# A change to a kernel

A Trainium2 kernel in Tile for eight cores. Each change is traced through the code before it is run; then its result is given, and at the end why.

## The inputs

From the reference program:

~~~python
kernel_name = 'mk_macaron_d1_jaxref_r8_71a774'
~~~

The reference program's inputs, by name, type and shape, before any split over the cores:

~~~text
L0_attn_x: bfloat16 [2, 2048, 256]
L0_attn_conv_w: bfloat16 [3, 256, 192]
L0_attn_conv_b: bfloat16 [192]
L0_attn_wq: bfloat16 [64, 8, 64]
L0_attn_bq: bfloat16 [8, 64]
L0_attn_wk: bfloat16 [64, 8, 64]
L0_attn_bk: bfloat16 [8, 64]
L0_attn_wv: bfloat16 [64, 8, 64]
L0_attn_bv: bfloat16 [8, 64]
L0_attn_wo: bfloat16 [8, 64, 64]
L0_attn_bo: bfloat16 [64]
L0_attn_proj_w: bfloat16 [64, 256]
L0_attn_proj_b: bfloat16 [256]
L0_ffn_gate_up_proj: bfloat16 [8, 352, 256]
L0_ffn_down_proj: bfloat16 [8, 256, 176]
L0_ffn_router_w: bfloat16 [8, 256]
~~~

## The kernel

This version passes the check below.

~~~python
import numpy as np
import concourse.bass as bass
import concourse.tile as tile
from concourse import mybir
BF = mybir.dt.bfloat16
FH = mybir.dt.float16
F32 = mybir.dt.float32
ACTF = mybir.ActivationFunctionType
ALU = mybir.AluOpType
AX = mybir.AxisListType
GROUPS = [list(range(8))]
def input_shard_spec():
    return {"L0_attn_x": ("core_a", ("core_b", "hbm"), None)}
def kernel(tc, ins, outs):
    nc = tc.nc
    V, S, G, T, DS = nc.vector, nc.scalar, nc.gpsimd, nc.tensor, nc.sync
    ins = {k: v[tuple(slice(None) for _ in v.shape)] for k, v in ins.items()}
    x = ins["L0_attn_x"]
    out = outs[0][:, :, :]
    with tc.sbuf_pool(name="const", bufs=1) as cp, \
            tc.sbuf_pool(name="work", bufs=2) as wp, \
            tc.psum_pool(name="ps", bufs=1) as pp:
        def ps(shape, dt, *_):
            n = int(np.prod(shape[1:]))
            t = pp.tile([128, 512 if dt == F32 else 1024], dt, tag="r", bufs=8, name="ps")
            v = t[0:shape[0], 0:n]
            if len(shape) == 3:
                v = v.rearrange("p (a b) -> p a b", a=shape[1])
            elif len(shape) == 4:
                v = v.rearrange("p (a b c) -> p a b c", a=shape[1], b=shape[2])
            return v
        wz = cp.tile([128, 512], BF, name="wz")
        V.memset(wz[:], 0.0)
        def ident(dt, name):
            t = cp.tile([128, 128], dt, name=name)
            G.memset(t[:], 0.0)
            G.affine_select(out=t[:], in_=t[:], compare_op=ALU.not_equal, fill=1.0, base=0,
                            pattern=[[-1, 128]], channel_multiplier=1)
            return t
        idb = ident(BF, "idb")
        idh = ident(FH, "idh")
        tb = cp.tile([128, 1], F32, name="tb")
        V.memset(tb[:], 0.0)
        S.activation(out=tb[:], in_=tb[:], func=ACTF.Silu)
        mh = cp.tile([128, 2], F32, name="mh")
        V.memset(mh[:], -0.5)
        xv = x.rearrange("a (t p) d -> p (a t) d", p=128)
        xs = [None] * 4
        xh = []
        for half in (1, 0):
            t = cp.tile([128, 2, 256], BF, name="xs%d" % half)
            (DS if half else S).dma_start(out=t[:], in_=xv[:, half * 2:half * 2 + 2, :])
            xs[half * 2], xs[half * 2 + 1] = t[:, 0, :], t[:, 1, :]
        gsrc = ins["L0_ffn_gate_up_proj"].rearrange("e r d -> (e r d)").rearrange("(s p f) -> p s f", s=2, p=128)
        wn = []
        JC = [(0, 3), (3, 6), (6, 9), (9, 11)]
        def load_wn(c):
            a, b = JC[c]
            t = cp.tile([128, 2, (b - a) * 256], BF, name="wn%d" % c)
            (DS, S)[c % 2].dma_start(out=t[:], in_=gsrc[:, :, a * 256:b * 256])
            wn.append(t)
        load_wn(0)
        rwn = cp.tile([8, 256], BF, name="rwn")
        S.dma_start(out=rwn[:], in_=ins["L0_ffn_router_w"])
        load_wn(1)
        wqkv = cp.tile([64, 3, 512], BF, name="wqkv")
        won = cp.tile([128, 4, 64], BF, name="won")
        pw = cp.tile([64, 256], BF, name="pw")
        for i, n in enumerate(("wq", "wk", "wv")):
            DS.dma_start(out=wqkv[:, i, :], in_=ins["L0_attn_" + n].rearrange("d h k -> d (h k)"))
        load_wn(2)
        load_wn(3)
        S.dma_start(out=won[:], in_=ins["L0_attn_wo"].rearrange("h k o -> (h k) o").rearrange("(c p) o -> p c o", p=128))
        S.dma_start(out=pw[:], in_=ins["L0_attn_proj_w"])
        dn = []
        for dt in range(2):
            t = cp.tile([128, 8, 176], BF, name="dn%d" % dt)
            DS.dma_start(out=t[:], in_=ins["L0_ffn_down_proj"][:, dt * 128:(dt + 1) * 128, :].rearrange("e p h -> p e h"))
            dn.append(t[:].rearrange("p e h -> p (e h)"))
        cw = cp.tile([128, 3, 2, 192], BF, name="cw")
        for t in range(3):
            DS.dma_start(out=cw[:, t, :, :],
                         in_=ins["L0_attn_conv_w"][t, :, :].rearrange("(k p) c -> p k c", p=128))
        bqv = cp.tile([128, 2, 4], BF, name="bqv")
        cb = cp.tile([128, 2], BF, name="cb")
        bo = cp.tile([64, 1], BF, name="bo")
        pbn = cp.tile([1, 256], BF, name="pbn")
        with nc.allow_non_contiguous_dma(reason="small bias columns"):
            DS.dma_start(out=bqv[:, 0, :], in_=ins["L0_attn_bq"].rearrange("h k -> (h k)").rearrange("(c p) -> p c", p=128))
            DS.dma_start(out=bqv[:, 1, :], in_=ins["L0_attn_bv"].rearrange("h k -> (h k)").rearrange("(c p) -> p c", p=128))
            cbs = ins["L0_attn_conv_b"]
            DS.dma_start(out=cb[0:64, 0:1], in_=cbs[64:128].unsqueeze(1))
            DS.dma_start(out=cb[64:128, 0:1], in_=cbs[64:128].unsqueeze(1))
            DS.dma_start(out=cb[0:64, 1:2], in_=cbs[0:64].unsqueeze(1))
            DS.dma_start(out=cb[64:128, 1:2], in_=cbs[128:192].unsqueeze(1))
            DS.dma_start(out=bo[:], in_=ins["L0_attn_bo"].unsqueeze(1))
            DS.dma_start(out=pbn[:], in_=ins["L0_attn_proj_b"].unsqueeze(0))
        pid = DS.partition_id()
        selt = np.zeros((8, 8), np.float32)
        for r in range(8):
            if r % 4:
                selt[r, r - 1] = 1.0
        seld = nc.inline_tensor(selt, name="halo_sel")
        hsel = cp.tile([128, 8], F32, name="hsel")
        DS.dma_start(out=hsel[:], in_=seld[bass.ds(pid, 1), :].partition_broadcast(128))
        pwm = ps([128, 512], F32, "t", 2)
        for i in range(6):
            T.matmul(pwm[:], lhsT=wz[:, 0:128], rhs=wz[:], start=True, stop=True)
        def ln_stats(src, tag):
            n = len(src)
            st = wp.tile([128, n, 6], F32, tag="st" + tag, name="st", bufs=3)
            mv = wp.tile([128, n, 2], F32, tag="mv" + tag, name="mv", bufs=3)
            for t in range(n):
                V.bn_stats(out=st[:, t, :], in_=src[t])
                V.bn_aggr(out=mv[:, t, :], in_=st[:, t, :])
            ve = wp.tile([128, n], F32, tag="ve" + tag, name="ve", bufs=3)
            V.tensor_scalar(out=ve[:], in0=mv[:, :, 1], scalar1=1e-5, scalar2=None, op0=ALU.add)
            rs = wp.tile([128, n], F32, tag="rs" + tag, name="rs", bufs=3)
            G.tensor_tensor(out=rs[:], in0=ve[:], in1=mh[:, 0:n], op=ALU.pow)
            return mv, rs
        def norm(src, mv, rs, t, tag):
            h = wp.tile([128, 256], FH, tag="h" + tag, name="h", bufs=3)
            V.tensor_scalar(out=h[:], in0=src, scalar1=mv[:, t, 0:1], scalar2=rs[:, t:t + 1],
                            op0=ALU.subtract, op1=ALU.mult)
            return h
        def transpose_h(h):
            pt = ps([128, 2, 128], FH, "t", 2)
            for k in range(2):
                T.transpose(pt[:, k, :], h[:, k * 128:(k + 1) * 128], idh[:])
            return pt
        h1T = [cp.tile([128, 2, 128], FH, name="h1T%d" % i) for i in range(4)]
        xT = cp.tile([128, 2, 512], BF, name="xT")
        lnx = [None, None]
        def ln_x(half):
            lnx[half] = ln_stats([xs[half * 2], xs[half * 2 + 1]], "a%d" % half)
            for c in (1, 0):
                pt = transpose_h(norm(xs[half * 2 + c], lnx[half][0], lnx[half][1], c, "a"))
                S.copy(out=h1T[half * 2 + c][:], in_=pt[:])
        selT = cp.tile([8, 8, 16], FH, name="selT")
        G.memset(selT[:], 0.0)
        G.affine_select(out=selT[:], in_=selT[:], compare_op=ALU.not_equal, fill=1.0, base=0,
                        pattern=[[-1, 8], [0, 16]], channel_multiplier=1)
        onesb = cp.tile([128, 128], BF, name="onesb")
        V.memset(onesb[:], 1.0)
        wT = [cp.tile([128, 2, 2, 128], BF, name="wT%d" % j) for j in range(11)]
        dT = [cp.tile([128, min(4, 11 - j), 256], BF, name="dT%d" % j) for j in (0, 4, 8)]
        def wt_transpose(j):
            pt = ps([128, 2, 2, 128], BF, "t", 2)
            w = wn[j // 3]
            o = (j % 3) * 256
            for k in range(2):
                for s in range(2):
                    T.transpose(pt[:, k, s, :], w[:, s, o + k * 128:o + (k + 1) * 128], idb[:])
            src = pt[:].rearrange("p k s (e g q) -> p g (k s e) q", g=2, q=16)
            dst = wT[j][:].rearrange("p g k (e q) -> p g (k e) q", q=16)
            if j % 2:
                S.copy(out=dst, in_=src)
            else:
                V.tensor_copy(out=dst, in_=src)
        def dn_transpose(i):
            n = min(4, 11 - i * 4)
            pt = ps([128, n, 2, 128], BF, "t", 2)
            for jj in range(n):
                for dt in range(2):
                    T.transpose(pt[:, jj, dt, :], dn[dt][:, bass.DynSlice(i * 4 + jj, 128, 11)], idb[:])
            (S.copy if i % 2 else V.tensor_copy)(
                out=dT[i][:].rearrange("p j d -> p (j d)"), in_=pt[:].rearrange("p j t d -> p (j t d)"))
        def router(lg, n, tag):
            m8 = wp.tile([128, n, 8], F32, tag="m8" + tag, name="m8")
            for t in range(n):
                V.max(out=m8[:, t, :], in_=lg[:, t, :])
            df = wp.tile([128, n], F32, tag="df" + tag, name="df")
            V.tensor_tensor(out=df[:], in0=m8[:, :, 0], in1=m8[:, :, 1], op=ALU.subtract)
            th = wp.tile([128, n], F32, tag="th" + tag, name="th")
            S.activation(out=th[:], in_=df[:], func=ACTF.Tanh, scale=0.5)
            hi = wp.tile([128, n], F32, tag="hi" + tag, name="hi")
            V.tensor_scalar(out=hi[:], in0=th[:], scalar1=0.5, scalar2=None, op0=ALU.mult)
            lo = wp.tile([128, n], F32, tag="lo" + tag, name="lo")
            V.tensor_scalar(out=lo[:], in0=th[:], scalar1=-0.25, scalar2=0.25, op0=ALU.mult, op1=ALU.add)
            bc = lambda a: a.unsqueeze(2).broadcast_to([128, n, 8])
            g1 = wp.tile([128, n, 8], F32, tag="g1" + tag, name="g1")
            V.tensor_tensor(out=g1[:], in0=lg[:], in1=bc(m8[:, :, 0]), op=ALU.is_ge)
            g2 = wp.tile([128, n, 8], F32, tag="g2" + tag, name="g2")
            V.tensor_tensor(out=g2[:], in0=lg[:], in1=bc(m8[:, :, 1]), op=ALU.is_ge)
            V.tensor_tensor(out=g1[:], in0=g1[:], in1=bc(hi[:]), op=ALU.mult)
            V.tensor_tensor(out=g1[:], in0=g1[:], in1=bc(lo[:]), op=ALU.add)
            cwt = wp.tile([128, n, 8], FH, tag="cwt" + tag, name="cwt")
            V.tensor_tensor(out=cwt[:], in0=g1[:], in1=g2[:], op=ALU.mult)
            pt = ps([8, n, 128], FH, "t", 2)
            for t in range(n):
                T.transpose(pt[:, t, :], cwt[:, t, :], idh[:])
            cT = wp.tile([8, n * 128], FH, tag="cT" + tag, name="cT")
            V.tensor_copy(out=cT[:], in_=pt[:].rearrange("e t p -> e (t p)"))
            px = ps([128, n * 128], F32, "t", 2)
            T.matmul(px[:], lhsT=selT[:].rearrange("e a b -> e (a b)"), rhs=cT[:], start=True, stop=True)
            cwx = wp.tile([128, n * 128], FH, tag="cwx" + tag, name="cwx")
            S.copy(out=cwx[:], in_=px[:])
            return cwx
        JG = [(0, 4), (4, 8), (8, 11)]
        def gate_up(hT, cwx, act, silus):
            for gi, (j0, j1) in enumerate(JG):
                n = j1 - j0
                pg = ps([128, n, 128], F32)
                pu = ps([128, n, 128], F32)
                for pt, g in ((pg, 0), (pu, 1)):
                    for j in range(j0, j1):
                        for k in range(2):
                            T.matmul(pt[:, j - j0, :], lhsT=wT[j][:, g, k, :], rhs=hT[:, k, :],
                                     start=(k == 0), stop=(k == 1))
                sg = wp.tile([128, 4, 128], FH, tag="sg", name="sg", bufs=4)
                silus.append(S.activation(out=sg[:, 0:n, :], in_=pg[:], func=ACTF.Silu))
                su = wp.tile([128, 4, 128], FH, tag="su", name="su", bufs=9)
                V.tensor_tensor(out=su[:, 0:n, :], in0=sg[:, 0:n, :], in1=pu[:], op=ALU.mult)
                a = wp.tile([128, 4, 128], FH, tag="act%d" % gi, name="act", bufs=3)
                (G if gi == 1 else V).tensor_tensor(out=a[:, 0:n, :], in0=su[:, 0:n, :],
                                                    in1=cwx.unsqueeze(1).broadcast_to([128, n, 128]), op=ALU.mult)
                act.append(a)
                yield
        def down(act):
            pd = ps([128, 256], F32)
            for j in range(11):
                T.matmul(pd[:], lhsT=act[j // 4][:, j % 4, :], rhs=dT[j // 4][:, j % 4, :],
                         start=(j == 0), stop=(j == 10))
            return pd
        rwT = cp.tile([128, 2, 8], BF, name="rwT")
        def first_router():
            pt = ps([128, 2, 8], BF, "t", 2)
            for k in range(2):
                T.transpose(pt[:, k, :], rwn[:, k * 128:(k + 1) * 128], idb[0:8, 0:8])
            V.tensor_copy(out=rwT[:], in_=pt[:])
            for k in range(2):
                pt = ps([128, 512], BF, "t", 2)
                for t in range(4):
                    T.transpose(pt[:, t * 128:(t + 1) * 128], xs[t][:, k * 128:(k + 1) * 128], idb[:])
                S.copy(out=xT[:, k, :], in_=pt[:])
            yield
            pl = ps([128, 5, 8], F32, "t", 2)
            for k in range(2):
                T.matmul(pl[:, 4, :], lhsT=onesb[:], rhs=rwT[:, k, :], start=(k == 0), stop=(k == 1))
            for t in range(4):
                for k in range(2):
                    T.matmul(pl[:, t, :], lhsT=xT[:, k, t * 128:(t + 1) * 128], rhs=rwT[:, k, :],
                             start=(k == 0), stop=(k == 1))
            csw = cp.tile([128, 8], F32, name="csw")
            V.tensor_copy(out=csw[:], in_=pl[:, 4, :])
            lg = wp.tile([128, 4, 8], F32, name="lg")
            for hh in range(2):
                sl = slice(hh * 2, hh * 2 + 2)
                mv, rs = lnx[hh]
                V.tensor_tensor(out=lg[:, sl, :], in0=mv[:, :, 0:1].broadcast_to([128, 2, 8]),
                                in1=csw[:].unsqueeze(1).broadcast_to([128, 2, 8]), op=ALU.mult)
                V.tensor_tensor(out=lg[:, sl, :], in0=pl[:, sl, :], in1=lg[:, sl, :], op=ALU.subtract)
                V.tensor_tensor(out=lg[:, sl, :], in0=lg[:, sl, :], in1=rs[:].unsqueeze(2).broadcast_to([128, 2, 8]), op=ALU.mult)
            yield
            cwx1.append(router(lg, 4, "a"))
        wqT = cp.tile([128, 4, 128], BF, name="wqT")
        wkT = cp.tile([128, 4, 2, 64], BF, name="wkT")
        wvT = cp.tile([128, 4, 2, 64], BF, name="wvT")
        am = cp.tile([128, 4, 128], FH, name="am")
        ub = cp.tile([128, 4], F32, name="ub")
        wop = cp.tile([128, 4, 256], FH, name="wop")
        bm = cp.tile([128, 4, 256], FH, name="bm")
        cst = cp.tile([128, 256], F32, name="cst")
        cbf = cp.tile([128, 2], F32, name="cbf")
        cwa = cp.tile([128, 3, 2, 2, 2, 64], BF, name="cwa")
        kbd = [cp.tile([128, 2, 128], FH, name="kbd%d" % b) for b in range(4)]
        vb = [cp.tile([128, 65], FH, name="vb%d" % b) for b in range(4)]
        mq = cp.tile([128, 128], BF, name="mq")
        ms = cp.tile([128, 128], BF, name="ms")
        def attn_consts():
            for t in (wqT, wkT, wvT):
                G.memset(t[:], 0.0)
            for b in range(4):
                G.memset(kbd[b][:], 0.0)
                G.memset(vb[b][:, 64:65], 1.0)
            G.memset(mq[:], 0.0)
            G.affine_select(out=mq[:], in_=mq[:], compare_op=ALU.is_ge, fill=-1e9, base=0,
                            pattern=[[-1, 128]], channel_multiplier=1)
            G.memset(ms[:], 0.0)
            G.affine_select(out=ms[:], in_=ms[:], compare_op=ALU.is_ge, fill=-1e9, base=0,
                            pattern=[[1, 128]], channel_multiplier=-1)
        def attn_fold():
            for i, dst in ((0, wqT), (1, wkT), (2, wvT)):
                pt = ps([128, 4, 64], BF, "t", 2)
                for c in range(4):
                    T.transpose(pt[:, c, :], wqkv[:, i, c * 128:(c + 1) * 128], idb[0:64, 0:64])
                if i == 0:
                    V.tensor_copy(out=dst[:, :, 0:64], in_=pt[:])
                else:
                    V.tensor_copy(out=dst[0:64, :, 0, :], in_=pt[0:64, :, :])
                    V.tensor_copy(out=dst[64:128, :, 1, :], in_=pt[64:128, :, :])
            pt = ps([64, 4, 128], BF, "t", 2)
            for c in range(4):
                T.transpose(pt[:, c, :], won[:, c, :], idb[:])
            woT = cp.tile([64, 4, 128], BF, name="woT")
            S.copy(out=woT[:], in_=pt[:])
            pa = ps([128, 4, 128], F32, "t", 2)
            for c in range(4):
                T.matmul(pa[:, c, :], lhsT=wqT[:, c, :], rhs=wkT[:, c, :, :].rearrange("p a b -> p (a b)"),
                         start=True, stop=True)
            S.activation(out=am[:], in_=pa[:], func=ACTF.Copy, scale=0.125)
            for hh in range(2):
                pt = ps([128, 2, 256], F32, "t", 2)
                for c in range(2):
                    T.matmul(pt[:, c, :], lhsT=woT[:, hh * 2 + c, :], rhs=pw[:], start=True, stop=True)
                S.copy(out=wop[:, hh * 2:hh * 2 + 2, :], in_=pt[:])
            for hh in range(2):
                pt = ps([128, 2, 256], F32, "t", 2)
                for c in range(2):
                    T.matmul(pt[:, c, :], lhsT=wvT[:, hh * 2 + c, :, :].rearrange("p a b -> p (a b)"),
                             rhs=wop[:, hh * 2 + c, :], start=True, stop=True)
                S.copy(out=bm[:, hh * 2:hh * 2 + 2, :], in_=pt[:])
        def attn_bias():
            pu_ = ps([128, 4], F32, "t", 2)
            for c in range(4):
                T.matmul(pu_[:, c:c + 1], lhsT=wkT[:, c, :, :].rearrange("p a b -> p (a b)"), rhs=bqv[:, 0, c:c + 1],
                         start=True, stop=True)
            V.tensor_scalar(out=ub[:], in0=pu_[:], scalar1=0.125, scalar2=None, op0=ALU.mult)
            pc = ps([128, 256], F32, "t", 2)
            for c in range(4):
                T.matmul(pc[:], lhsT=bqv[:, 1, c:c + 1].broadcast_to([128, 128]), rhs=wop[:, c, :],
                         start=(c == 0), stop=False)
            T.matmul(pc[:], lhsT=bo[:].broadcast_to([64, 128]), rhs=pw[:], start=False, stop=False)
            T.matmul(pc[:], lhsT=onesb[0:1, :], rhs=pbn[:], start=False, stop=True)
            S.copy(out=cst[:], in_=pc[:])
            G.tensor_copy(out=cbf[:], in_=cb[:])
            G.tensor_copy(out=cwa[:, :, :, 0, 0, :], in_=cw[:, :, :, 64:128])
            G.tensor_copy(out=cwa[:, :, :, 0, 1, :], in_=cw[:, :, :, 64:128])
            G.tensor_copy(out=cwa[:, :, :, 1, 0, :], in_=cw[:, :, :, 0:64])
            G.tensor_copy(out=cwa[:, :, :, 1, 1, :], in_=cw[:, :, :, 128:192])
        x1 = [cp.tile([128, 256], F32, name="x1_%d" % b) for b in range(4)]
        xr = [cp.tile([128, 256], F32, name="xr_%d" % b) for b in range(4)]
        x2 = [cp.tile([128, 256], F32, name="x2_%d" % b) for b in range(4)]
        h2T = [cp.tile([128, 2, 130], FH, name="h2T%d" % b) for b in range(4)]
        h3T = [cp.tile([128, 2, 128], FH, name="h3T%d" % b) for b in range(4)]
        ob = [cp.tile([128, 256], BF, name="ob%d" % b) for b in range(4)]
        hall = cp.tile([128, 8, 4], FH, name="hall")
        hm = cp.tile([128, 4], FH, name="hm")
        oall = [cp.tile([128, 8, 256], BF, name="oall%d" % b) for b in range(4)]
        sil1, sil2, cwx1 = [], [], []
        def ffn1(b, after_down=None):
            act = []
            yield from gate_up(h1T[b], cwx1[0][:, b * 128:(b + 1) * 128], act, sil1)
            pd = down(act)
            V.tensor_tensor(out=x1[b][:], in0=pd[:], in1=xs[b], op=ALU.add)
            G.tensor_tensor(out=xr[b][:], in0=x1[b][:], in1=cst[:], op=ALU.add)
            yield
            mv, rs = ln_stats([x1[b][:]], "b")
            h = norm(x1[b][:], mv, rs, 0, "b")
            yield
            pt = transpose_h(h)
            S.copy(out=h2T[b][:, :, 2:130], in_=pt[:])
            if b == 3:
                V.tensor_copy(out=hm[:].rearrange("p (k t) -> p k t", k=2), in_=pt[:, :, 126:128])
            else:
                V.tensor_copy(out=h2T[b + 1][:, :, 0:2], in_=pt[:, :, 126:128])
            yield
        exps = []
        def attention(b):
            pk = ps([128, 2, 128], F32, "t", 2)
            for m in (1, 0):
                i = 0
                for t in range(3):
                    for k in range(2):
                        T.matmul(pk[:, m, :], lhsT=cwa[:, t, k, m, :, :].rearrange("p a b -> p (a b)"),
                                 rhs=h2T[b][:, k, t:t + 128], start=(i == 0), stop=(i == 5))
                        i += 1
            qv = wp.tile([128, 128], FH, tag="qv", name="qv", bufs=4)
            V.tensor_scalar(out=qv[:], in0=pk[:, 1, :], scalar1=cbf[:, 1:2], scalar2=None, op0=ALU.add)
            for par in range(2):
                sl = slice(par * 64, par * 64 + 64)
                S.activation(out=kbd[b][sl, par, :], in_=pk[sl, 0, :], func=ACTF.Identity, bias=cbf[sl, 0:1])
            yield
            pq = ps([128, 4, 128], F32, "t", 2)
            for c in range(4):
                T.matmul(pq[:, c, :], lhsT=am[:, c, :], rhs=qv[:], start=True, stop=True)
            qt = wp.tile([128, 4, 128], FH, tag="qt", name="qt", bufs=4)
            V.tensor_tensor(out=qt[:], in0=pq[:], in1=ub[:].unsqueeze(2).broadcast_to([128, 4, 128]), op=ALU.add)
            yield
            mn = wp.tile([128, 4, 2], FH, tag="mn", name="mn", bufs=4)
            for hh in range(2):
                p1 = ps([128, 2, 2, 128], F32, "g", 2)
                T.matmul(p1[:].rearrange("p a b s -> p (a b) s"), lhsT=idb[:], rhs=mq[:].unsqueeze(1).broadcast_to([128, 4, 128]),
                         start=True, stop=False)
                for c in range(2):
                    T.matmul(p1[:, c, :, :].rearrange("p a s -> p (a s)"), lhsT=qt[:, hh * 2 + c, :],
                             rhs=kbd[b][:].rearrange("p a s -> p (a s)"), start=False, stop=(c == 1))
                V.tensor_reduce(out=mn[:, hh * 2:hh * 2 + 2, :], in_=p1[:], axis=AX.X, op=ALU.max, negate=True)
            pv = ps([128, 128], FH, "t", 2)
            T.transpose(pv[:], qv[:], idh[:])
            S.copy(out=vb[b][:, 0:64], in_=pv[:, 64:128])
            yield
            cx = wp.tile([128, 4, 2, 64], FH, tag="cx", name="cx", bufs=4)
            for par in range(2):
                p2 = ps([128, 4, 128], F32, "u", 2)
                T.matmul(p2[:], lhsT=idb[:], rhs=ms[:].unsqueeze(1).broadcast_to([128, 4, 128]), start=True, stop=False)
                T.matmul(p2[:], lhsT=kbd[b][:, par, :], rhs=qt[:].rearrange("p c q -> p (c q)"), start=False, stop=False)
                for c in range(4):
                    T.matmul(p2[:, c, :], lhsT=mn[:, c, par:par + 1].broadcast_to([128, 128]), rhs=idh[:],
                             start=False, stop=(c == 3))
                pr = wp.tile([128, 4, 128], BF, tag="P%d" % par, name="P", bufs=4)
                if par:
                    yield
                exps.append(S.activation(out=pr[:], in_=p2[:], func=ACTF.Exp))
                pcx = ps([128, 4, 65], F32, "d", 2)
                for c in range(4):
                    T.matmul(pcx[:, c, :], lhsT=pr[:, c, :], rhs=vb[b][:], start=True, stop=True)
                rd = wp.tile([128, 4], F32, tag="rd", name="rd", bufs=4)
                V.reciprocal(out=rd[:], in_=pcx[:, :, 64])
                V.tensor_tensor(out=cx[:, :, par, :], in0=pcx[:, :, 0:64], in1=rd[:].unsqueeze(2).broadcast_to([128, 4, 64]), op=ALU.mult)
            yield
            pt = ps([128, 4, 128], FH, "t", 2)
            for c in range(4):
                T.transpose(pt[:, c, :], cx[:, c, :, :].rearrange("p a d -> p (a d)"), idh[:])
            cxT = wp.tile([128, 4, 128], FH, tag="cxT", name="cxT", bufs=4)
            S.copy(out=cxT[:], in_=pt[:])
            yield
            po = ps([128, 256], F32, "d", 2)
            for c in range(4):
                T.matmul(po[:], lhsT=cxT[:, c, :], rhs=bm[:, c, :], start=(c == 0), stop=(c == 3))
            V.tensor_tensor(out=x2[b][:], in0=po[:], in1=xr[b][:], op=ALU.add)
            yield
            mv, rs = ln_stats([x2[b][:]], "c")
            h = norm(x2[b][:], mv, rs, 0, "c")
            yield
            pt = transpose_h(h)
            S.copy(out=h3T[b][:], in_=pt[:])
            yield
        def ffn2(b):
            pl2 = ps([128, 1, 8], F32)
            for k in range(2):
                T.matmul(pl2[:, 0, :], lhsT=h3T[b][:, k, :], rhs=rwT[:, k, :], start=(k == 0), stop=(k == 1))
            lg2 = wp.tile([128, 1, 8], F32, tag="lg2", name="lg2")
            V.tensor_copy(out=lg2[:], in_=pl2[:])
            cwx = router(lg2, 1, "b")
            act = []
            yield
            yield from gate_up(h3T[b], cwx[:], act, sil2)
            pd = down(act)
            V.tensor_tensor(out=ob[b][:], in0=pd[:], in1=x2[b][:], op=ALU.add)
            inc = cc.remote_dma_broadcast_einops(oall[b][:], ob[b][:], remote_sem=cc.sems[b], repeat="R p f -> S p R f")
            cc.wait_inc(cc.sems[b], inc, acquire=[oall[b][:]])
            DS.dma_start(out=of[:, b, :, :], in_=oall[b][:])
            yield
        def nosync(after, before, why):
            tc.add_manual_dep(after.ins, before.ins.name,
                              mybir.DependencyInfo(mybir.DependencyClass.NoSync, mybir.DependencyReason.DATA), reason=why)
        of = out.rearrange("a t d -> (a t) d").rearrange("(r b p) d -> p b r d", r=8, p=128)
        def run(*gens):
            gens = list(gens)
            while gens:
                for g in list(gens):
                    if next(g, gens) is gens:
                        gens.remove(g)
        def step(g, n=1):
            for _ in range(n):
                next(g, None)
        with tc.collective(replica_groups=GROUPS, shared_outs=[hall[:]] + [o[:] for o in oall], sems=5) as cc:
            ln_x(1)
            wt_transpose(0)
            r1 = first_router()
            step(r1)
            for j in range(1, 4):
                wt_transpose(j)
            ln_x(0)
            step(r1, 2)
            step(r1)
            f3, f2 = ffn1(3), ffn1(2)
            attn_consts()
            step(f3)
            for j in range(4, 8):
                wt_transpose(j)
            step(f3)
            for j in range(8, 11):
                wt_transpose(j)
            step(f3)
            step(f2, 3)
            for i in range(3):
                dn_transpose(i)
            attn_fold()
            attn_bias()
            run(f3)
            inc = cc.remote_dma_broadcast_einops(hall[:], hm[:], remote_sem=cc.sems[4], repeat="R p f -> S p R f")
            cc.wait_inc(cc.sems[4], inc, acquire=[hall[:]])
            run(f2, ffn1(1))
            f0, a3 = ffn1(0), attention(3)
            step(f0, 3)
            a2 = attention(2)
            run(f0, a3, a2)
            hw_ = cp.tile([128, 8, 4], F32, name="hw_")
            V.tensor_tensor(out=hw_[:], in0=hall[:], in1=hsel[:].unsqueeze(2).broadcast_to([128, 8, 4]), op=ALU.mult)
            with nc.allow_low_precision(reason="one nonzero term"):
                V.tensor_reduce(out=h2T[0][:, :, 0:2], in_=hw_[:].rearrange("p r (k t) -> p k t r", k=2), axis=AX.X, op=ALU.add)
            run(attention(1), attention(0))
            run(ffn2(3))
            run(ffn2(2))
            run(ffn2(1))
            run(ffn2(0))
            nosync(exps[0], sil1[-1], "exp table after silu")
            for e in exps:
                nosync(sil2[0], e, "silu table after exp")
~~~

## The check

Each version is built for the chip and then run in the instruction-level simulator with its race detector on. The run must end, and the outputs must be finite and agree with the reference within bounds. A version can fail by a data race, a semaphore race, a deadlock, NaN or inf, wrong values, a read of memory that it has not written, or a refusal by the build. The simulator fills memory that was never written with NaN and refuses most reads of bytes that still belong to an earlier tile. Tile gives a tile its slot at its first write; tiles of one tag take their slots in the order in which the code first writes them, while other ready work may be reordered; a deadlock over slots is found when the kernel is built.

## Change 1, to the kernel above

~~~diff
--- before.py
+++ after.py
@@ -108,18 +108,18 @@
             T.matmul(pwm[:], lhsT=wz[:, 0:128], rhs=wz[:], start=True, stop=True)
         def ln_stats(src, tag):
             n = len(src)
-            st = wp.tile([128, n, 6], F32, tag="st" + tag, name="st", bufs=3)
-            mv = wp.tile([128, n, 2], F32, tag="mv" + tag, name="mv", bufs=3)
+            st = wp.tile([128, n, 6], F32, tag="st" + tag, name="st", bufs=4)
+            mv = wp.tile([128, n, 2], F32, tag="mv" + tag, name="mv", bufs=4)
             for t in range(n):
                 V.bn_stats(out=st[:, t, :], in_=src[t])
                 V.bn_aggr(out=mv[:, t, :], in_=st[:, t, :])
-            ve = wp.tile([128, n], F32, tag="ve" + tag, name="ve", bufs=3)
-            V.tensor_scalar(out=ve[:], in0=mv[:, :, 1], scalar1=1e-5, scalar2=None, op0=ALU.add)
-            rs = wp.tile([128, n], F32, tag="rs" + tag, name="rs", bufs=3)
+            rs = wp.tile([128, n], F32, tag="rs" + tag, name="rs", bufs=4)
+            ve = wp.tile([128, n], F32, tag="ve" + tag, name="ve", bufs=4)
+            G.tensor_scalar(out=ve[:], in0=mv[:, :, 1], scalar1=1e-5, scalar2=None, op0=ALU.add)
             G.tensor_tensor(out=rs[:], in0=ve[:], in1=mh[:, 0:n], op=ALU.pow)
             return mv, rs
         def norm(src, mv, rs, t, tag):
-            h = wp.tile([128, 256], FH, tag="h" + tag, name="h", bufs=3)
+            h = wp.tile([128, 256], FH, tag="h" + tag, name="h", bufs=4)
             V.tensor_scalar(out=h[:], in0=src, scalar1=mv[:, t, 0:1], scalar2=rs[:, t:t + 1],
                             op0=ALU.subtract, op1=ALU.mult)
             return h
@@ -133,9 +133,13 @@
         lnx = [None, None]
         def ln_x(half):
             lnx[half] = ln_stats([xs[half * 2], xs[half * 2 + 1]], "a%d" % half)
+            yield
+            h = [norm(xs[half * 2 + c], lnx[half][0], lnx[half][1], c, "a") for c in (1, 0)]
+            yield
             for c in (1, 0):
-                pt = transpose_h(norm(xs[half * 2 + c], lnx[half][0], lnx[half][1], c, "a"))
+                pt = transpose_h(h[1 - c])
                 S.copy(out=h1T[half * 2 + c][:], in_=pt[:])
+                yield
         selT = cp.tile([8, 8, 16], FH, name="selT")
         G.memset(selT[:], 0.0)
         G.affine_select(out=selT[:], in_=selT[:], compare_op=ALU.not_equal, fill=1.0, base=0,
@@ -165,7 +169,7 @@
                     T.transpose(pt[:, jj, dt, :], dn[dt][:, bass.DynSlice(i * 4 + jj, 128, 11)], idb[:])
             (S.copy if i % 2 else V.tensor_copy)(
                 out=dT[i][:].rearrange("p j d -> p (j d)"), in_=pt[:].rearrange("p j t d -> p (j t d)"))
-        def router(lg, n, tag):
+        def router(lg, n, tag, res):
             m8 = wp.tile([128, n, 8], F32, tag="m8" + tag, name="m8")
             for t in range(n):
                 V.max(out=m8[:, t, :], in_=lg[:, t, :])
@@ -186,18 +190,20 @@
             V.tensor_tensor(out=g1[:], in0=g1[:], in1=bc(lo[:]), op=ALU.add)
             cwt = wp.tile([128, n, 8], FH, tag="cwt" + tag, name="cwt")
             V.tensor_tensor(out=cwt[:], in0=g1[:], in1=g2[:], op=ALU.mult)
+            yield
             pt = ps([8, n, 128], FH, "t", 2)
             for t in range(n):
                 T.transpose(pt[:, t, :], cwt[:, t, :], idh[:])
             cT = wp.tile([8, n * 128], FH, tag="cT" + tag, name="cT")
             V.tensor_copy(out=cT[:], in_=pt[:].rearrange("e t p -> e (t p)"))
+            yield
             px = ps([128, n * 128], F32, "t", 2)
             T.matmul(px[:], lhsT=selT[:].rearrange("e a b -> e (a b)"), rhs=cT[:], start=True, stop=True)
             cwx = wp.tile([128, n * 128], FH, tag="cwx" + tag, name="cwx")
             S.copy(out=cwx[:], in_=px[:])
-            return cwx
+            res.append(cwx)
         JG = [(0, 4), (4, 8), (8, 11)]
-        def gate_up(hT, cwx, act, silus):
+        def gate_up(hT, su, silus):
             for gi, (j0, j1) in enumerate(JG):
                 n = j1 - j0
                 pg = ps([128, n, 128], F32)
@@ -209,13 +215,19 @@
                                      start=(k == 0), stop=(k == 1))
                 sg = wp.tile([128, 4, 128], FH, tag="sg", name="sg", bufs=4)
                 silus.append(S.activation(out=sg[:, 0:n, :], in_=pg[:], func=ACTF.Silu))
-                su = wp.tile([128, 4, 128], FH, tag="su", name="su", bufs=9)
-                V.tensor_tensor(out=su[:, 0:n, :], in0=sg[:, 0:n, :], in1=pu[:], op=ALU.mult)
+                t = wp.tile([128, 4, 128], FH, tag="su%d" % gi, name="su", bufs=4)
+                V.tensor_tensor(out=t[:, 0:n, :], in0=sg[:, 0:n, :], in1=pu[:], op=ALU.mult)
+                su.append(t)
+                yield
+        def combine(su, cwx):
+            act = []
+            for gi, (j0, j1) in enumerate(JG):
+                n = j1 - j0
                 a = wp.tile([128, 4, 128], FH, tag="act%d" % gi, name="act", bufs=3)
-                (G if gi == 1 else V).tensor_tensor(out=a[:, 0:n, :], in0=su[:, 0:n, :],
+                (G if gi == 0 else V).tensor_tensor(out=a[:, 0:n, :], in0=su[gi][:, 0:n, :],
                                                     in1=cwx.unsqueeze(1).broadcast_to([128, n, 128]), op=ALU.mult)
                 act.append(a)
-                yield
+            return act
         def down(act):
             pd = ps([128, 256], F32)
             for j in range(11):
@@ -252,7 +264,8 @@
                 V.tensor_tensor(out=lg[:, sl, :], in0=pl[:, sl, :], in1=lg[:, sl, :], op=ALU.subtract)
                 V.tensor_tensor(out=lg[:, sl, :], in0=lg[:, sl, :], in1=rs[:].unsqueeze(2).broadcast_to([128, 2, 8]), op=ALU.mult)
             yield
-            cwx1.append(router(lg, 4, "a"))
+            yield from router(lg, 4, "a", cwx1)
+            yield
         wqT = cp.tile([128, 4, 128], BF, name="wqT")
         wkT = cp.tile([128, 4, 2, 64], BF, name="wkT")
         wvT = cp.tile([128, 4, 2, 64], BF, name="wvT")
@@ -289,33 +302,38 @@
                 else:
                     V.tensor_copy(out=dst[0:64, :, 0, :], in_=pt[0:64, :, :])
                     V.tensor_copy(out=dst[64:128, :, 1, :], in_=pt[64:128, :, :])
+                yield
             pt = ps([64, 4, 128], BF, "t", 2)
             for c in range(4):
                 T.transpose(pt[:, c, :], won[:, c, :], idb[:])
             woT = cp.tile([64, 4, 128], BF, name="woT")
             S.copy(out=woT[:], in_=pt[:])
+            yield
             pa = ps([128, 4, 128], F32, "t", 2)
             for c in range(4):
                 T.matmul(pa[:, c, :], lhsT=wqT[:, c, :], rhs=wkT[:, c, :, :].rearrange("p a b -> p (a b)"),
                          start=True, stop=True)
             S.activation(out=am[:], in_=pa[:], func=ACTF.Copy, scale=0.125)
+            yield
             for hh in range(2):
                 pt = ps([128, 2, 256], F32, "t", 2)
                 for c in range(2):
                     T.matmul(pt[:, c, :], lhsT=woT[:, hh * 2 + c, :], rhs=pw[:], start=True, stop=True)
                 S.copy(out=wop[:, hh * 2:hh * 2 + 2, :], in_=pt[:])
+            yield
             for hh in range(2):
                 pt = ps([128, 2, 256], F32, "t", 2)
                 for c in range(2):
                     T.matmul(pt[:, c, :], lhsT=wvT[:, hh * 2 + c, :, :].rearrange("p a b -> p (a b)"),
                              rhs=wop[:, hh * 2 + c, :], start=True, stop=True)
                 S.copy(out=bm[:, hh * 2:hh * 2 + 2, :], in_=pt[:])
-        def attn_bias():
+            yield
             pu_ = ps([128, 4], F32, "t", 2)
             for c in range(4):
                 T.matmul(pu_[:, c:c + 1], lhsT=wkT[:, c, :, :].rearrange("p a b -> p (a b)"), rhs=bqv[:, 0, c:c + 1],
                          start=True, stop=True)
             V.tensor_scalar(out=ub[:], in0=pu_[:], scalar1=0.125, scalar2=None, op0=ALU.mult)
+            yield
             pc = ps([128, 256], F32, "t", 2)
             for c in range(4):
                 T.matmul(pc[:], lhsT=bqv[:, 1, c:c + 1].broadcast_to([128, 128]), rhs=wop[:, c, :],
@@ -328,6 +346,7 @@
             G.tensor_copy(out=cwa[:, :, :, 0, 1, :], in_=cw[:, :, :, 64:128])
             G.tensor_copy(out=cwa[:, :, :, 1, 0, :], in_=cw[:, :, :, 0:64])
             G.tensor_copy(out=cwa[:, :, :, 1, 1, :], in_=cw[:, :, :, 128:192])
+            yield
         x1 = [cp.tile([128, 256], F32, name="x1_%d" % b) for b in range(4)]
         xr = [cp.tile([128, 256], F32, name="xr_%d" % b) for b in range(4)]
         x2 = [cp.tile([128, 256], F32, name="x2_%d" % b) for b in range(4)]
@@ -339,13 +358,15 @@
         oall = [cp.tile([128, 8, 256], BF, name="oall%d" % b) for b in range(4)]
         sil1, sil2, cwx1 = [], [], []
         def ffn1(b, after_down=None):
-            act = []
-            yield from gate_up(h1T[b], cwx1[0][:, b * 128:(b + 1) * 128], act, sil1)
+            su = []
+            yield from gate_up(h1T[b], su, sil1)
+            act = combine(su, cwx1[0][:, b * 128:(b + 1) * 128])
+            yield
             pd = down(act)
             V.tensor_tensor(out=x1[b][:], in0=pd[:], in1=xs[b], op=ALU.add)
             G.tensor_tensor(out=xr[b][:], in0=x1[b][:], in1=cst[:], op=ALU.add)
-            yield
             mv, rs = ln_stats([x1[b][:]], "b")
+            yield
             h = norm(x1[b][:], mv, rs, 0, "b")
             yield
             pt = transpose_h(h)
@@ -376,6 +397,9 @@
                 T.matmul(pq[:, c, :], lhsT=am[:, c, :], rhs=qv[:], start=True, stop=True)
             qt = wp.tile([128, 4, 128], FH, tag="qt", name="qt", bufs=4)
             V.tensor_tensor(out=qt[:], in0=pq[:], in1=ub[:].unsqueeze(2).broadcast_to([128, 4, 128]), op=ALU.add)
+            pv = ps([128, 128], FH, "t", 2)
+            T.transpose(pv[:], qv[:], idh[:])
+            S.copy(out=vb[b][:, 0:64], in_=pv[:, 64:128])
             yield
             mn = wp.tile([128, 4, 2], FH, tag="mn", name="mn", bufs=4)
             for hh in range(2):
@@ -386,25 +410,24 @@
                     T.matmul(p1[:, c, :, :].rearrange("p a s -> p (a s)"), lhsT=qt[:, hh * 2 + c, :],
                              rhs=kbd[b][:].rearrange("p a s -> p (a s)"), start=False, stop=(c == 1))
                 V.tensor_reduce(out=mn[:, hh * 2:hh * 2 + 2, :], in_=p1[:], axis=AX.X, op=ALU.max, negate=True)
-            pv = ps([128, 128], FH, "t", 2)
-            T.transpose(pv[:], qv[:], idh[:])
-            S.copy(out=vb[b][:, 0:64], in_=pv[:, 64:128])
             yield
             cx = wp.tile([128, 4, 2, 64], FH, tag="cx", name="cx", bufs=4)
+            prs = []
             for par in range(2):
-                p2 = ps([128, 4, 128], F32, "u", 2)
+                p2 = ps([128, 4, 128], F32)
                 T.matmul(p2[:], lhsT=idb[:], rhs=ms[:].unsqueeze(1).broadcast_to([128, 4, 128]), start=True, stop=False)
                 T.matmul(p2[:], lhsT=kbd[b][:, par, :], rhs=qt[:].rearrange("p c q -> p (c q)"), start=False, stop=False)
                 for c in range(4):
                     T.matmul(p2[:, c, :], lhsT=mn[:, c, par:par + 1].broadcast_to([128, 128]), rhs=idh[:],
                              start=False, stop=(c == 3))
                 pr = wp.tile([128, 4, 128], BF, tag="P%d" % par, name="P", bufs=4)
-                if par:
-                    yield
                 exps.append(S.activation(out=pr[:], in_=p2[:], func=ACTF.Exp))
-                pcx = ps([128, 4, 65], F32, "d", 2)
+                prs.append(pr)
+            yield
+            for par in range(2):
+                pcx = ps([128, 4, 65], F32)
                 for c in range(4):
-                    T.matmul(pcx[:, c, :], lhsT=pr[:, c, :], rhs=vb[b][:], start=True, stop=True)
+                    T.matmul(pcx[:, c, :], lhsT=prs[par][:, c, :], rhs=vb[b][:], start=True, stop=True)
                 rd = wp.tile([128, 4], F32, tag="rd", name="rd", bufs=4)
                 V.reciprocal(out=rd[:], in_=pcx[:, :, 64])
                 V.tensor_tensor(out=cx[:, :, par, :], in0=pcx[:, :, 0:64], in1=rd[:].unsqueeze(2).broadcast_to([128, 4, 64]), op=ALU.mult)
@@ -419,8 +442,8 @@
             for c in range(4):
                 T.matmul(po[:], lhsT=cxT[:, c, :], rhs=bm[:, c, :], start=(c == 0), stop=(c == 3))
             V.tensor_tensor(out=x2[b][:], in0=po[:], in1=xr[b][:], op=ALU.add)
-            yield
             mv, rs = ln_stats([x2[b][:]], "c")
+            yield
             h = norm(x2[b][:], mv, rs, 0, "c")
             yield
             pt = transpose_h(h)
@@ -432,10 +455,15 @@
                 T.matmul(pl2[:, 0, :], lhsT=h3T[b][:, k, :], rhs=rwT[:, k, :], start=(k == 0), stop=(k == 1))
             lg2 = wp.tile([128, 1, 8], F32, tag="lg2", name="lg2")
             V.tensor_copy(out=lg2[:], in_=pl2[:])
-            cwx = router(lg2, 1, "b")
-            act = []
-            yield
-            yield from gate_up(h3T[b], cwx[:], act, sil2)
+            su, cwx = [], []
+            rt, gu = router(lg2, 1, "b", cwx), gate_up(h3T[b], su, sil2)
+            for _ in range(3):
+                next(rt, None)
+                yield
+                next(gu, None)
+                yield
+            act = combine(su, cwx[0][:])
+            yield
             pd = down(act)
             V.tensor_tensor(out=ob[b][:], in0=pd[:], in1=x2[b][:], op=ALU.add)
             inc = cc.remote_dma_broadcast_einops(oall[b][:], ob[b][:], remote_sem=cc.sems[b], repeat="R p f -> S p R f")
@@ -446,56 +474,41 @@
             tc.add_manual_dep(after.ins, before.ins.name,
                               mybir.DependencyInfo(mybir.DependencyClass.NoSync, mybir.DependencyReason.DATA), reason=why)
         of = out.rearrange("a t d -> (a t) d").rearrange("(r b p) d -> p b r d", r=8, p=128)
-        def run(*gens):
-            gens = list(gens)
-            while gens:
-                for g in list(gens):
-                    if next(g, gens) is gens:
-                        gens.remove(g)
-        def step(g, n=1):
-            for _ in range(n):
-                next(g, None)
-        with tc.collective(replica_groups=GROUPS, shared_outs=[hall[:]] + [o[:] for o in oall], sems=5) as cc:
-            ln_x(1)
-            wt_transpose(0)
-            r1 = first_router()
-            step(r1)
-            for j in range(1, 4):
-                wt_transpose(j)
-            ln_x(0)
-            step(r1, 2)
-            step(r1)
-            f3, f2 = ffn1(3), ffn1(2)
-            attn_consts()
-            step(f3)
-            for j in range(4, 8):
-                wt_transpose(j)
-            step(f3)
-            for j in range(8, 11):
-                wt_transpose(j)
-            step(f3)
-            step(f2, 3)
-            for i in range(3):
-                dn_transpose(i)
-            attn_fold()
-            attn_bias()
-            run(f3)
+        def halo_send():
             inc = cc.remote_dma_broadcast_einops(hall[:], hm[:], remote_sem=cc.sems[4], repeat="R p f -> S p R f")
             cc.wait_inc(cc.sems[4], inc, acquire=[hall[:]])
-            run(f2, ffn1(1))
-            f0, a3 = ffn1(0), attention(3)
-            step(f0, 3)
-            a2 = attention(2)
-            run(f0, a3, a2)
+            yield
+        def halo_recv():
             hw_ = cp.tile([128, 8, 4], F32, name="hw_")
             V.tensor_tensor(out=hw_[:], in0=hall[:], in1=hsel[:].unsqueeze(2).broadcast_to([128, 8, 4]), op=ALU.mult)
             with nc.allow_low_precision(reason="one nonzero term"):
                 V.tensor_reduce(out=h2T[0][:, :, 0:2], in_=hw_[:].rearrange("p r (k t) -> p k t r", k=2), axis=AX.X, op=ALU.add)
-            run(attention(1), attention(0))
-            run(ffn2(3))
-            run(ffn2(2))
-            run(ffn2(1))
-            run(ffn2(0))
+            yield
+        def consts():
+            attn_consts()
+            yield
+        def seq(f, n):
+            for i in range(n):
+                f(i)
+                yield
+        plan = """
+            l1 l1 l1 l1 W W r W W C l0 l0 l1 r
+            f3 W W W W l0 l0 r f3 f2 W W W f3 r w w f2 r f2 D w D f3 w D f2 f3 w w
+            f1 f2 f3 f1 f3 hs f1 f2 f1 f2
+            f0 f1 a3 f0 f1 a3 f1 a2 f0 a3 a2 f0 f0 a2 f0 a3 f0 hr
+            a1 a0 a2 a3 a1 a0 a2 a1 a3 a0 a2 a3 a1 a3 a2 a0 a3 a1 a2 g3 g3 a0 a1 a2 g3 g3
+            a0 a1 g3 g3 g3 a0 a1 g2 a1 a0 g2 g3 a0 g2 g2 g2 g2 g1 g2 g1 g2 g1 g1 g0 g1 g0 g1 g0
+        """.split()
+        with tc.collective(replica_groups=GROUPS, shared_outs=[hall[:]] + [o[:] for o in oall], sems=5) as cc:
+            gens = {"l1": ln_x(1), "l0": ln_x(0), "W": seq(wt_transpose, 11), "D": seq(dn_transpose, 3),
+                    "r": first_router(), "w": attn_fold(), "C": consts(), "hs": halo_send(), "hr": halo_recv()}
+            for b in range(4):
+                gens["f%d" % b], gens["a%d" % b], gens["g%d" % b] = ffn1(b), attention(b), ffn2(b)
+            for k in plan:
+                next(gens[k], None)
+            for k, g in gens.items():
+                for _ in g:
+                    print("left over", k)
             nosync(exps[0], sil1[-1], "exp table after silu")
             for e in exps:
                 nosync(sil2[0], e, "silu table after exp")
~~~

### Trace

1. The hunks in order.
 - `ln_stats`, `norm`: `st`, `mv`, `ve`, `rs`, `h` go from 3 to 4 bufs, and the `ve` add moves from `V` to `G`.
 - `ln_x`: becomes a generator with four yields.
 - `router`: becomes a generator with two inner yields that appends `cwx` to `res`.
 - `gate_up`: keeps `su` under tags `su0..su2` with 4 bufs. New `combine` multiplies by `cwx`, with `G` on group 0.
 - `first_router`: `yield from router`, then a yield.
 - `attn_fold` and `attn_bias`: merged into one generator with yields. The buffers are `wqT/wkT/wvT`, `woT`, `am`, `wop`, `bm`, `ub`, `cst`, `cbf`, `cwa`.
 - `ffn1`: calls `combine` after `gate_up`; its stats move before a yield.
 - `attention`: the `pv` transpose moves earlier, `prs` is collected and the `pcx` loop is split off.
 - `ffn2`: interleaves `rt` and `gu`.
 - Driver: `run`/`step` give way to the `plan` string, plus a final drain of leftover generators.

2. `G.tensor_scalar(out=ve[:], in0=mv[:, :, 1], ...)`: `mv` and `ve` are `wp` tiles in SBUF, and the scalar is an immediate. The Trainium skill bars GpSimd from PSUM, and none is touched here. `ve` is then read by `G.tensor_tensor(... op=ALU.pow)`, on the same engine and over the same partitions. Tile's tracked dependency covers the pair. Legal.

3. `combine` on `G` for group 0: `su[0]`, `cwx` and `a` are all fp16 SBUF tiles. Slices `0:n` use n = 4, 4, 3, and the reader `down` takes `act[j // 4][:, j % 4, :]`, with j = 10 giving group 2, index 2. Every index read has been written.

4. `ln_x`: `h` is built in the order c = 1, 0, so `h[1 - c]` gives `h[0]` for c = 1 and `h[1]` for c = 0. The pairing is right. Four `ha` tiles in all against 4 bufs, so no wait for a slot.

5. Is `cwx1[0]` there when `combine` first asks for it? `first_router` has five segments: `rwT/xT`; `pl/lg`; the router up to `cwt`; `cT`; `px/cwx` with the append. The plan's `r` tokens are one after `W W`, one at the end of line 1, then three in line 2, the fifth after `w w f2`. The fourth `f3`, where `combine` runs, comes after `D w D`, behind that fifth `r`. `lnx[0]` is set by the first `l0`, before the second `r`. Closed.

6. Weights: four `W` in line 1 precede the first `f3` (wT 0..3). Four more precede the second `f3` (4..7), and three more the third (8..10). `h1T[3]` and `h1T[2]` come from the four opening `l1`; `h1T[1]` and `h1T[0]` from the four `l0`. `f2`'s first three steps are behind the same `W` tokens. Closed.

7. `down` for block 3 is the fifth `f3`. The three `D` tokens stand before it: `D w D f3 w D f2 f3`. `dT[0..2]` are written in time.

8. The same fifth `f3` step also runs `G.tensor_tensor(out=xr[b][:], in0=x1[b][:], in1=cst[:], op=ALU.add)`. Who has written `cst`? The only writer is `S.copy(out=cst[:], in_=pc[:])`, in the last segment of `attn_fold`. Counting its yields:
 - the `yield` at the end of the body of `for i, dst in ...` runs three times (1 to 3);
 - after `woT`, 4;
 - after `am`, 5;
 - after the `wop` loop, 6;
 - after the `bm` loop, 7;
 - after `ub`, 8;
 - after `cst`, `cbf` and `cwa`, 9.
 So nine calls of `w` are needed before `cst`, `cbf` and `cwa` exist.

9. The `w` tokens in line 2, `... f3 r w w f2 r f2 D w D f3 w D f2 f3 w w`: two, then a third after `D`, a fourth after the fourth `f3`, and two at the end. That is six. Lines 1, 3, 4, 5 and 6 hold no lower-case `w`. At the fifth `f3` only four have run, so `woT` is the newest result, and `cst` is five segments away.

10. Could the yield in the `for i` loop be meant as one after the loop? It is indented at the level of `if i == 0:` and `else:`, so it is in the body and gives three. Even with a single yield there, segments would number seven, and `cst` would still lie beyond the fourth and the sixth `w`. The shortage does not depend on that reading.

11. The rest of `attn_fold` runs only in `for k, g in gens.items(): for _ in g: print("left over", k)`, after the whole plan. By then the following have been issued without a writer in front of them:
 - `xr[3]`, `xr[2]`, `xr[1]`, `xr[0]` from `cst`;
 - `attention` matmuls from `cwa`, with `cbf` as scalar and bias;
 - `qt` from `ub`;
 - `po` from `bm`.
 Dependencies follow the order in which the code writes its instructions, so the late writes stand behind these reads and cannot serve them. `am` (fifth `w`) and `wop` (sixth) are written in line 2, before any `a` token.

12. Could an earlier write to those bytes make the read finite? `cst`, `cwa`, `cbf`, `ub` and `bm` are single tiles in `cp` with `bufs=1`. None has a memset: `attn_consts` clears only `wqT`, `wkT`, `wvT`, `kbd`, `mq`, `ms` and sets a `vb` column. So the bytes of `cst` at its first read are unwritten. Whether the builder rejects a read that precedes the tile's first write or the simulator meets NaN fill is not settled by the printed code. Both are the same fault, a read of never-written memory.

13. The remaining places, briefly.
 - Halo: `f3` has seven segments, five in line 2 and two in line 3 before `hs`, so `hm` is written before the send. `hr` precedes the first `a0`.
 - `f2`'s seventh step, which writes `h2T[3][:, :, 0:2]`, ends line 3 before the first `a3`. `f1`'s seventh precedes the first `a2`; `f0`'s seventh precedes `a1`.
 - `attention` has nine segments. `a3`'s ninth precedes the first `g3`, so `h3T[3]` is ready.
 - `ffn2`: after three `next(rt)`, `cwx[0]` is appended, because the third call runs to the end.
 - The generators' PSUM tiles are each written and evacuated within one segment, so the eight `r` slots turn over without a tile held across a yield.

14. Weighing: the engine, tag and `combine` changes hold. The plan holds except for `w`, which is advanced six times out of nine. The first fault met is `xr[3]` reading `cst`, and it is certain on every schedule, since nothing written earlier fills `cst`. `cwa`, `cbf`, `ub` and `bm` follow in the same way. A cycle over the missing slot is a lesser possibility for how it shows. The forecast is failure by a read of memory that was never written.

Verdict before the run: it reads memory that it has not written, or goes out of bounds (chance of passing: 3 in 100).

### Result

The version read memory that it had not written, or went out of bounds.

~~~text
concourse.bass_interp.WorkerFailure: Worker process crashed during simulation: 1 (exit code 1), 2 (exit code 1), 3 (exit code 1), 4 (exit code 1), 5 (exit code 1), 6 (exit code 1), 7 (exit code 1), 8 (exit code 1)
Worker 1 raised RuntimeError: Attempt to read data for sbuf tensor cst_207 (id: 58) accessed memory that's uninitialized
(The other workers' errors are in this exception's `raised`, and on stderr.)
~~~

## Trying a fix

Steps 8 and 9: the message's uninitialized `cst_207` is `cst`, whose write needs nine `w` tokens. The new plan gives four before the fifth `f3` and six overall. A repair owes five before that `f3`. The same shortage, harmless because drained, leaves `g1` two short and `g0` five.

~~~diff
--- before.py
+++ after.py
@@ -494,9 +494,9 @@
         plan = """
             l1 l1 l1 l1 W W r W W C l0 l0 l1 r
-            f3 W W W W l0 l0 r f3 f2 W W W f3 r w w f2 r f2 D w D f3 w D f2 f3 w w
+            f3 W W W W l0 l0 r f3 f2 W W W f3 r w w f2 r f2 D w D f3 w D f2 w w w w w f3
             f1 f2 f3 f1 f3 hs f1 f2 f1 f2
             f0 f1 a3 f0 f1 a3 f1 a2 f0 a3 a2 f0 f0 a2 f0 a3 f0 hr
             a1 a0 a2 a3 a1 a0 a2 a1 a3 a0 a2 a3 a1 a3 a2 a0 a3 a1 a2 g3 g3 a0 a1 a2 g3 g3
-            a0 a1 g3 g3 g3 a0 a1 g2 a1 a0 g2 g3 a0 g2 g2 g2 g2 g1 g2 g1 g2 g1 g1 g0 g1 g0 g1 g0
+            a0 a1 g3 g3 g3 a0 a1 g2 a1 a0 g2 g3 a0 g2 g2 g2 g2 g1 g2 g1 g2 g1 g1 g0 g1 g0 g1 g0 g1 g1 g0 g0 g0 g0 g0
         """.split()
         with tc.collective(replica_groups=GROUPS, shared_outs=[hall[:]] + [o[:] for o in oall], sems=5) as cc:
~~~

All nine `attn_fold` segments now stand before the first `xr` add, so `cst`, `cwa`, `cbf`, `ub` and `bm` are written before every reader. `C` already cleared the folded weights. The generators' PSUM tiles still live within one segment, and `cwxb` holds at most two tiles against two bufs. The counts for `f`, `a`, `r` and `g` now close. The remaining risk is a fault in the reordered halo or attention code that the early stop hid. Chance of passing: 90 in 100.

The patched version passed the check.

The run passed, so `cst` now has its writer ahead of the fifth `f3`; the patched version was not run on a chip. The patch cures the fault. Five `w` segments now stand in a row just before the fifth `f3`. The added `g1` and `g0` tokens take over the drain's work, and no run tested them alone. Instead, the `xr` adds could have been moved behind a ninth `w` placed before the first `a3`; that was not run.

## Why change 1 failed

The rule is that in straight-line code a read is served only by a write traced before it; the message shows the simulator refusing a read of uninitialized memory, and the order comes from the code. Before the change, `attn_fold()` and `attn_bias()` were called outright before `run(f3)`, which resumed block 3 at its `down`. A chip would be harmed too (not run): the add would take whatever bytes SBUF held as the bias constant, and nothing in the program fills them earlier.

The trace in hindsight. Step 9 decided it, with the nine segments counted in step 8. Step 14's "The plan holds except for `w`" is right about writers and readers; it leaves out that `g1` and `g0` also fall short of their eight segments, harmlessly. The result settles the doubt left open in step 12: the build accepted the program and the simulator raised the error. It also ends step 14's lesser possibility, "A cycle over the missing slot", which was a guess. The unwritten reads of `cwa`, `cbf`, `ub` and `bm` in step 11 are absent from the patched version, where all nine `w` precede the first `a3`.

To carry over. When straight-line setup becomes a generator advanced by a hand-written schedule, count its yields against its tokens, and check that the segment writing each constant is stepped before the first token whose segment reads it. A drain loop at the end traces the leftover writes after every reader that the plan has already stepped.
